# A change to a kernel

A Trainium2 kernel in raw Bass. Each change is traced through the code before it is run; then its result is given, and at the end why.

## The inputs

The reference program's inputs, by name, type and shape:

~~~text
x: float32 [1250, 512]
src: int32 [20000]
dst: int32 [20000]
edge_weight: float32 [20000]
node_vec1: float32 [1250, 1]
L0_gnn_W: float32 [512, 512]
L1_gnn_f_w1: float32 [64, 16]
L1_gnn_f_b1: float32 [16]
L1_gnn_f_w2: float32 [16, 16]
L1_gnn_f_b2: float32 [16]
L1_gnn_s1_w: float32 [4, 16, 512]
L1_gnn_s1_b: float32 [4, 512]
L1_gnn_b1_w: float32 [4, 16, 512]
L1_gnn_b1_b: float32 [4, 512]
L1_gnn_wq: float32 [4, 512, 512]
L1_gnn_bq: float32 [4, 512]
L1_gnn_wk: float32 [4, 512, 512]
L1_gnn_bk: float32 [4, 512]
L1_gnn_wv: float32 [4, 512, 512]
L1_gnn_bv: float32 [4, 512]
L1_gnn_wo: float32 [4, 512, 512]
L1_gnn_bo: float32 [4, 512]
L1_gnn_s2_w: float32 [4, 16, 512]
L1_gnn_s2_b: float32 [4, 512]
L1_gnn_b2_w: float32 [4, 16, 512]
L1_gnn_b2_b: float32 [4, 512]
L1_gnn_m_w1: float32 [4, 512, 512]
L1_gnn_m_b1: float32 [4, 512]
L1_gnn_m_w2: float32 [4, 512, 512]
L1_gnn_m_b2: float32 [4, 512]
L2_gnn_eps: float32 [1]
L2_gnn_W1: float32 [512, 512]
L2_gnn_b1: float32 [512]
L2_gnn_gamma1: float32 [512]
L2_gnn_beta1: float32 [512]
L2_gnn_W2: float32 [512, 512]
L2_gnn_b2: float32 [512]
L2_gnn_gamma2: float32 [512]
L2_gnn_beta2: float32 [512]
L3_gnn_Ws: float32 [8, 512, 64]
L3_gnn_Wb: float32 [8, 64]
L3_gnn_a_w: float32 [8, 128]
L3_gnn_a_b: float32 [8]
~~~

## The kernel

This version passes the check below. Parts that the changes do not touch are left out, as marked.

~~~python
from contextlib import ExitStack
import numpy as np
import concourse.bass as bass
from concourse import mybir
ALU = mybir.AluOpType
ACT = mybir.ActivationFunctionType
AX = mybir.AxisListType
F32 = mybir.dt.float32
F32R = mybir.dt.float32r
BF16 = mybir.dt.bfloat16
F16 = mybir.dt.float16
I32 = mybir.dt.int32
NODES, DIM, EDGES = 1250, 512, 20000
# ... lines 14 to 24 stand in the diff
MASKED = -1.0e30
EPS = 1e-5
LAYERS1, HEADS1, HDIM1 = 4, 4, 128
COND, FREQS = 16, 32
# ... lines 29 to 31 left out
def packer(nc, start):
    at = [start]
    def place(name, shape, dtype):
        size = int(np.prod(shape[1:])) * (2 if dtype in (BF16, F16) else 4)
        t = nc.alloc_sbuf_tensor_at(name, shape, dtype, offset=SBUF_BASE + at[0])
        at[0] += -(-size // 32) * 32
        return t
    return place
def edge_bands(nc, fx, psum, src, dst, weight, count_rows, x):
    with ExitStack() as ctx:
        def sem(name):
            return ctx.enter_context(nc.semaphore(name))
        place = packer(nc, WORK1)
        rows_i = place("edge_rows_int", [128, 2, 2, TILE], I32)
# ... lines 46 to 68 stand in the diff
        count_src, weight_src, ident, ones = fx.count_src, fx.weight_src, fx.ident, fx.ones
        loaded = sem("edges_loaded")
        x_loaded = sem("x_loaded")
        consts = sem("constants_ready")
        floats = sem("edge_floats_ready")
        turned = sem("edges_turned")
        spread = sem("extremes_spread")
        colsok = sem("edge_columns_ready")
# ... lines 77 to 97 stand in the diff
            for a, v in enumerate((src, dst)):
                r = v.rearrange("(t e) -> t e", e=TILE)
                sp.dma_start(rows_i[:, a, 0, :], r[0:128, :]).then_inc(loaded, 16)
                sp.dma_start(rows_i[0:32, a, 1, :], r[128:ETILES, :]).then_inc(loaded, 16)
            r = weight.rearrange("(t e) -> t e", e=TILE)
# ... lines 103 to 118 stand in the diff
            pool.wait_ge(consts, 1)
            pool.affine_select(out=ident[:, :], in_=ident[:, :], compare_op=ALU.not_equal, fill=1.0,
                               base=0, pattern=[[-1, 128]], channel_multiplier=1).then_inc(consts, 1)
# ... lines 122 to 139 stand in the diff
            def step(ins):
                steps[0] += 1
                ins.then_inc(own, 1)
                dve.wait_ge(own, steps[0])
# ... lines 144 to 153 left out
            dve.wait_ge(consts, 6)
            for c, n in ((0, 128), (1, 32)):
                for e in range(2):
                    v.tensor_scalar(ext_b[0:n, e, c, :], ones[0:n, 0:BANDS], ext[0:n, e, c:c + 1], None,
                                    ALU.mult).then_inc(spread, 1)
            v.tensor_copy(ids[:, :], ids_i[:, :])
# ... lines 160 to 175 stand in the diff
            h = hit[0:BANDS]
            step(v.tensor_scalar(h[:, 0, :], high, band_at[0:BANDS, 0:1], None, ALU.is_ge))
            step(v.scalar_tensor_tensor(h[:, 1, :], low, band_at[0:BANDS, 1:2], h[:, 0, :], ALU.is_le, ALU.mult))
            step(v.tensor_tensor(h[:, 0, :], h[:, 1, :], up[0:BANDS, 1, :], ALU.mult))
# ... lines 180 to 187 stand in the diff
            for k in range(2):
                step(v.tensor_copy(row[0:1, k, :], psum[0:1, 5 * BANK + 64 * k:5 * BANK + 64 * k + BANDS]))
            step(v.tensor_tensor(row[0:1, 2, :], row[0:1, 1, :], row[0:1, 0, :], ALU.subtract))
            step(v.memset(row[0:1, 3, :], 1.0))
# ... lines 192 to 227 stand in the diff
            pe.wait_ge(floats, 6)
            for a in range(3):
                pe.transpose(psum[0:TILE, a * BANK:a * BANK + 128], rows_f[:, a, 0, :], ident[:, :]).then_inc(turned, 1)
                pe.transpose(psum[0:TILE, a * BANK + 128:a * BANK + ETILES], rows_f[0:32, a, 1, :],
                             ident[0:32, 0:32]).then_inc(turned, 1)
            pe.wait_ge(spread, 4)
            for e in range(2):
                for c, n in ((0, 128), (1, 32)):
                    pe.matmul(psum[0:BANDS, (3 + e) * BANK + 128 * c:(3 + e) * BANK + 128 * c + n], ext_b[0:n, e, c, :],
                              ident[0:n, 0:n], start=True, stop=True).then_inc(spread, 1)
            pe.wait_ge(spanned, 1)
            for k in range(2):
                mm = pe.matmul(psum[0:1, 5 * BANK + 64 * k:5 * BANK + 64 * k + BANDS], span[0:BANDS, k:k + 1],
                               ident[0:BANDS, 0:BANDS], start=True, stop=True)
# ... lines 242 to 311 stand in the diff
SLOT_A_AT = TURNED_AT + 2 * PLANE
SLOT_B_AT = SLOT_A_AT + PLANE
VALUES_AT = SLOT_B_AT + 4 * 5024
WORK_AT = VALUES_AT + TILES * DIM * 4
WORK_SIZE = 33280
HEADW_AT = WORK_AT + WORK_SIZE
CONDS_AT = HEADW_AT + 8192
FIXED_AT = CONDS_AT + 5024 + 4096 + 4096 + 4096
LAST_AT = WORK_AT + TILES * DIM * 4 + 640
ROW_TAIL = 2 * CHUNKS * DIM * 4
PI = float(np.pi)
class LastWeights:
    def __init__(self, nc):
        place = packer(nc, WORK_AT + TILES * DIM * 4)
# ... lines 326 to 330 left out
        place = packer(nc, LAST_AT)
        self.w_sb = place("projection_weights", [128, CHUNKS, DIM], F32)
        self.row_b = place("projection_bias_row", [128, DIM], F32)
class Fixed:
# ... lines 335 to 340 stand in the diff
        self.tiny = place("log_floor", [128, 1], F32)
        self.stats = place("norm_stats", [128, 2, 6], F32)
        self.moments = place("norm_moments", [128, 2, 2], F32)
# ... lines 344 to 349 left out
        self.nodes = packer(nc, WORK_AT)("nodes", [128, TILES, DIM], F32)
        self.count_src = packer(nc, LOGS_AT)("counts", [128, TILES, WIDE], F32)
        self.count_dst = packer(nc, LOGS_AT)("counts_by_target", [128, TILES, WIDE], F32)
        self.before = packer(nc, HEADW_AT)("layer_input", [128, TILES, DIM], F32)
        self.weight_src = packer(nc, TURNED_AT)("weights", [128, TILES, WIDE], F32)
        self.cond = packer(nc, CONDS_AT)("condition_parts", [96, NODES], F32R)
def wait_apart(eng, fx, sem, value):
    eng.wait_ge(sem, value)
    eng.sem_inc(fx.passed, 1)
def norm_stats(dve, fx, at, rows, own, own_value, var_ready):
    dve.bn_stats(fx.stats[0:TILE, at, :], rows).then_inc(own, 1)
    wait_apart(dve, fx, own, own_value)
    dve.bn_aggr(fx.moments[0:TILE, at, :], fx.stats[0:TILE, at, :]).then_inc(var_ready, 1)
def norm_std(nc, fx, at, std_ready):
    nc.scalar.activation(fx.std[0:TILE, at:at + 1], fx.moments[0:TILE, at, 1:2], ACT.Sqrt,
                         bias=fx.eps[0:TILE, :]).then_inc(std_ready, 1)
def norm_rows(dve, fx, at, out, rows, own, own_value):
    dve.reciprocal(fx.rstd[0:TILE, at:at + 1], fx.std[0:TILE, at:at + 1]).then_inc(own, 1)
    dve.wait_ge(own, own_value)
    return dve.tensor_scalar(out, rows, fx.moments[0:TILE, at, 0:1], fx.rstd[0:TILE, at:at + 1],
                             ALU.subtract, ALU.mult)
def log_counts(dve, counts, logs, scale, ready, own, steps):
    steps[0] += 1
    dve.tensor_scalar(counts, counts, 0.0, MASKED, ALU.is_equal, ALU.mult).then_inc(own, 1)
    dve.wait_ge(own, steps[0])
    dve.scalar_tensor_tensor(counts, logs, scale, counts, ALU.mult, ALU.add).then_inc(ready, 1)
def first_layer(nc, fx, psum, w0, noise, f_w1, f_b1, f_w2, f_b2, bq, bk, b1):
    with ExitStack() as ctx:
        def sem(name):
            return ctx.enter_context(nc.semaphore(name))
        place = packer(nc, TURNED_AT + TILES * WIDE * 4)
        sum_t = place("edge_sums_turned", [128, CHUNKS, NODES], F32)
        w_sb = place("first_weight", [128, CHUNKS, DIM], F32)
        place = packer(nc, VALUES_AT)
# ... lines 384 to 386 left out
        plain = place("condition_plain", [96, NODES], F32)
        logs = packer(nc, WORK_AT + TILES * DIM * 4)("plain_logs", [128, 2, NODES], F32)
        place = packer(nc, HEADW_AT)
# ... lines 390 to 417 left out
        def _(sp):
            sp.wait_ge(zeroed, 2)
            sp.dma_start(phase[:, :], noise.rearrange("n a -> a n").broadcast_to([2 * FREQS, NODES])).then_inc(n_loaded, 16)
# ... lines 421 to 431 left out
        def _(pool):
# ... lines 433 to 436 left out
            pool.iota(lane_i[:, :], [[0, 1]], base=0, channel_multiplier=1).then_inc(zeroed, 1)
        @block.vector
        def _(dve):
            steps = [0]
            def step(ins):
                steps[0] += 1
                ins.then_inc(own, 1)
                dve.wait_ge(own, steps[0])
# ... lines 445 to 469 left out
            for i in range(TILES + 1):
                if i < TILES:
                    row = fx.nodes[0:TILE, i, :]
                    dve.wait_ge(prod, i + 1)
                    dve.scalar_tensor_tensor(row, psum[0:TILE, (6 + i % 2) * BANK:(7 + i % 2) * BANK], 0.0, row,
                                             ALU.max, ALU.add).then_inc(added, 1)
                    dve.wait_ge(added, i + 1)
                    norm_stats(dve, fx, i % 2, row, stat_own, i + 1, var_ready)
                if i >= 1:
                    row = fx.nodes[0:TILE, i - 1, :]
# ... lines 480 to 482 left out
        def _(act):
# ... lines 484 to 489 left out
            nc.scalar.activation(plain[:, :], psum[0:96, 3 * BANK:3 * BANK + NODES], ACT.Identity, bias=fb2[:, :]).then_inc(cond_ready, 1)
# ... lines 491 to 540 left out
def second_layer(nc, fx, psum, spill, count_rows, wq, wk, wv, wo, m1, m2, bv, bo, b2, s1, sb1, t1, tb1, s2, sb2, t2, tb2):
    with ExitStack() as ctx:
        def sem(name):
            return ctx.enter_context(nc.semaphore(name))
        place = packer(nc, TURNED_AT)
        y_h = place("turned_high", [128, CHUNKS, NODES], F32R)
        y_l = place("turned_low", [128, CHUNKS, NODES], F32R)
        place = packer(nc, SLOT_A_AT)
# ... lines 549 to 551 left out
        place = packer(nc, SLOT_B_AT)
        wb = [place(f"slot_b_{p}", [128, CHUNKS, DIM], F32R) for p in ("high", "low")]
        row_b = place("slot_b_bias_row", [128, DIM], F32)
        place = packer(nc, SLOT_B_AT)
        qk = [[place(f"{w}_{p}", [128, NODES], F32R) for p in ("high", "low")] for w in ("queries", "keys")]
        place = packer(nc, VALUES_AT)
# ... lines 558 to 560 left out
        place = packer(nc, WORK_AT + TILES * DIM * 4)
# ... lines 562 to 564 left out
        place = packer(nc, WORK_AT)
# ... lines 566 to 571 left out
        place = packer(nc, CONDS_AT + 5024)
# ... lines 573 to 576 left out
        def sem(name):
            return ctx.enter_context(nc.semaphore("L1_" + name))
# ... lines 579 to 640 left out
        def cols(t):
# ... lines 642 to 646 left out
        def row_scores(dve, scores, i, T, scale):
            p = fx.peak[0:TILE, i % 2]
            dve.tensor_tensor_reduce(prob[0:TILE, i % 2, :], scores, fx.count_src[0:TILE, i, 0:NODES], scale, MASKED,
                                     ALU.add, ALU.max, p[:, 0:1]).then_inc(scored, 1)
            dve.wait_ge(scored, T + 1)
            dve.tensor_scalar(p[:, 1:2], p[:, 0:1], MASKED * 1e-5, -1.0, ALU.max, ALU.mult).then_inc(peaked, 1)
# ... lines 653 to 660 left out
        def _(sp):
# ... lines 662 to 665 left out
            def rows_of(w, b, c):
                return w[bass.ds(b, 1), c * 128:(c + 1) * 128, :].rearrange("a p n -> (a p) n")
            def head_of(w, b, h):
                return w[bass.ds(b, 1), :, h * HDIM1:(h + 1) * HDIM1].rearrange("a (c p) n -> p (a c) n", p=128)
            def condition(b, mats, ph):
                if ph == 1:
                    sp.wait_ge(conds_ready, 2 * b + 1)
                for k, (w, bias) in enumerate(mats):
                    sp.dma_start(raw[0:COND, k, :], w[bass.ds(b, 1)].rearrange("a c n -> (a c) n")).then_inc(raw_loaded, 16)
                    sp.dma_start(raw[COND:COND + 1, k, :], bias[bass.ds(b, 1), :]).then_inc(raw_loaded, 16)
# ... lines 676 to 681 stand in the diff
                    weight(b, i, rows_of(wv, b, i))
                bias_row(row_b, bv, b)
                for i in (0, 1):
                    weight(b, 4 + i, head_of((wq, wk)[i], b, 0))
                sp.wait_ge(y_ready, 20 * b + 10)
                sp.dma_start(spill[bass.ds(b, 1)].rearrange("a (t p) d -> p (a t) d", p=TILE), fx.nodes[0:TILE]).then_inc(x_spilled, 16)
# ... lines 688 to 699 left out
                for k, t in enumerate((0, TILES // 2)):
                    sp.dma_start(fx.nodes[0:TILE, t:t + TILES // 2],
                                 spill[bass.ds(b, 1), t * TILE:(t + TILES // 2) * TILE].rearrange("a (t p) d -> p (a t) d", p=TILE)).then_inc(x_back[k], 16)
# ... lines 703 to 712 left out
            sp.dma_start(fx.count_dst[0:TILE, :, 0:NODES],
                         count_rows[0:NODES, :].rearrange("(t p) s -> p t s", p=TILE)).then_inc(counts_loaded, 16)
# ... lines 715 to 719 left out
        def _(pool):
            def split(b, i, high, low):
# ... lines 722 to 727 left out
                nc.gpsimd.tensor_tensor(low, st, high.bitcast(F32), ALU.subtract).then_inc(w_ready, 1)
            def condition(b, ph):
                if ph == 1:
                    wait_apart(pool, fx, raw_loaded, 64 * (2 * b + ph + 1))
                    nc.gpsimd.tensor_copy(sw[64:96], raw[:, :, :]).then_inc(cond_own, 1)
                    wait_apart(pool, fx, cond_own, 4 * b + 2 * ph + 1)
                    nc.gpsimd.tensor_copy(sw[0:32], raw[:, :, :]).then_inc(cond_own, 1)
# ... lines 735 to 740 stand in the diff
            with pool.Fori(0, LAYERS1) as b:
                condition(b, 0)
                for i in range(4):
                    split(b, i, wa[0][:, i, :], wa[1][:, i, :])
                for i in (0, 1):
                    split(b, 4 + i, hw[:, 0, i], hw[:, 1, i])
                pool.wait_ge(bias_loaded, 48 * b + 16)
                for i in range(TILES + 1):
                    if i < TILES:
                        pool.wait_ge(v_copied, 10 * b + i + 1)
                        nc.gpsimd.tensor_tensor(vf[0:TILE, i % 2, :], vf[0:TILE, i % 2, :], row_b[0:TILE, :],
                                                ALU.add).then_inc(v_sum, 1)
                    if i >= 1:
                        t = i - 1
                        pool.wait_ge(v_high, 10 * b + t + 1)
                        nc.gpsimd.tensor_tensor(v_l[0:TILE, t, :], vf[0:TILE, t % 2, :], v_h[0:TILE, t, :],
                                                ALU.subtract).then_inc(v_low, 1)
                for h in range(HEADS1):
                    for j in range(TILES):
# ... lines 760 to 763 left out
                        nc.gpsimd.tensor_scalar(mass_diag[0:TILE, j % 2, :], fx.ident[0:TILE, 0:TILE],
                                                fx.mass[0:TILE, j, 2:3], None, ALU.mult).then_inc(diagonal, 1)
# ... lines 766 to 773 left out
                for i in range(12, 16):
                    pool.wait_ge(split_high, 24 * b + i + 1)
                    nc.gpsimd.tensor_tensor(wb[1][:, i - 12, :], stage[:, i % 2, :], wb[0][:, i - 12, :].bitcast(F32),
                                            ALU.subtract).then_inc(w_ready, 1)
                pool.wait_ge(bias_loaded, 48 * b + 32)
                for t in range(TILES):
                    if t % (TILES // 2) == 0:
                        pool.wait_ge(x_back[2 * t // TILES], 16 * b + 16)
                    nc.gpsimd.tensor_tensor(fx.nodes[0:TILE, t, :], fx.nodes[0:TILE, t, :], row_b[0:TILE, :],
                                            ALU.add).then_inc(x_biased, 1)
# ... lines 784 to 790 left out
                for t in range(TILES):
                    pool.wait_ge(y_ready, 20 * b + 10 + t + 1)
                    nc.gpsimd.tensor_tensor(fx.nodes[0:TILE, t, :], fx.nodes[0:TILE, t, :], row_a[0:TILE, :],
                                            ALU.add).then_inc(x2_biased, 1)
# ... lines 795 to 797 left out
        def _(pe):
# ... lines 799 to 813 left out
            def rows_product(t, n, weights, split=None, attended=None):
                for c in range(CHUNKS):
                    if split is not None:
                        pe.wait_ge(w_ready, split + c + 1)
# ... lines 818 to 827 left out
            with pe.Fori(0, LAYERS1) as b:
# ... lines 829 to 874 left out
                def turn(h, j):
                    pe.wait_ge(exped, 40 * b + 10 * h + j + 1)
                    for u in range(3):
                        U = 3 * j + u
                        if h > 0 or U >= 3:
                            pe.wait_ge(pt_low, 120 * b + 30 * h + U - 2)
# ... lines 881 to 884 left out
                def mass_on_rows(h, j):
# ... lines 886 to 888 left out
                    pe.matmul(bank(6)[:, cols(j % 2)], fx.ones[0:TILE, :], mass_diag[0:TILE, j % 2, :], start=True,
                              stop=True, skip_group_check=True).then_inc(rows_prod, 1)
# ... lines 891 to 952 left out
        def _(act):
# ... lines 954 to 965 left out
            with act.Fori(0, LAYERS1) as b:
# ... lines 967 to 1002 left out
                for h in range(HEADS1):
                    more = h < HEADS1 - 1
                    for i in range(TILES + 2):
# ... lines 1006 to 1008 left out
                        if 1 <= i <= TILES:
                            j = i - 1
                            for u in range(3):
                                U = 3 * j + u
# ... lines 1013 to 1052 left out
        def _(dve):
# ... lines 1054 to 1080 left out
            with dve.Fori(0, LAYERS1) as b:
# ... lines 1082 to 1109 left out
                for h in range(HEADS1):
                    more = h < HEADS1 - 1
                    for i in range(TILES + 2):
# ... lines 1113 to 1124 left out
                        if 1 <= i <= TILES:
                            j = i - 1
                            for u in range(3):
                                U = 3 * j + u
# ... lines 1129 to 1155 left out
                for n in range(GROUPS):
                    dve.wait_ge(h_rows, 20 * b + 4 * n + 4)
                    at = slice(250 * n, 250 * n + 250)
# ... lines 1159 to 1167 left out
def third_layer(nc, fx, lw, psum, eps, w1, b1, g1, be1, w2, b2, g2, be2, ws, wb, a_w, a_b):
    with ExitStack() as ctx:
        def sem(name):
            return ctx.enter_context(nc.semaphore("L2_" + name))
        before = fx.before
        counts = fx.count_dst
        place = packer(nc, TURNED_AT)
        plane = [place(f"batch_plane_{k}", [128, CHUNKS, NODES], F32) for k in range(2)]
        place = packer(nc, SLOT_A_AT)
# ... lines 1177 to 1191 left out
        def region(c):
            return psum[:, (c % 2) * 3 * BANK:(c % 2) * 3 * BANK + NODES]
# ... lines 1194 to 1224 left out
        def _(dve):
            for i in range(TILES + 1):
                if i < TILES:
                    row = fx.nodes[0:TILE, i, :]
# ... lines 1229 to 1237 left out
                    at = counts[0:TILE, i, i * TILE:(i + 1) * TILE]
                    dve.tensor_tensor(at, at, diagonal[0:TILE, :], ALU.add).then_inc(diag_ready, 1)
                if i >= 1:
                    row = fx.nodes[0:TILE, i - 1, :]
# ... lines 1242 to 1244 left out
            for n in range(2 * CHUNKS):
                k, j = n // CHUNKS, n % CHUNKS
                u = plane[1 - k][:, j, :]
                at = n % 2
# ... lines 1249 to 1262 left out
            for i in range(TILES + 1):
                if i < TILES:
                    row = fx.nodes[0:TILE, i, :]
# ... lines 1266 to 1269 left out
                if i >= 1:
                    row = fx.nodes[0:TILE, i - 1, :]
# ... lines 1272 to 1332 left out
def fourth_layer(nc, fx, lw, psum, count_rows, out):
    with ExitStack() as ctx:
        def sem(name):
            return ctx.enter_context(nc.semaphore("L3_" + name))
        logs = fx.count_dst
        place = packer(nc, TURNED_AT)
# ... lines 1339 to 1342 left out
        after = LAST_AT
        place = packer(nc, after)
# ... lines 1345 to 1349 left out
        place = packer(nc, after + CHUNKS * DIM * 4 + DIM * 4)
        wf = place("projected_rows", [128, 2, DIM], F32)
        wide = place("source_vectors_spread", [128, HEADS3, 128], F32)
        plain = packer(nc, after + 18432)("plain_logs_by_target", [128, 2, NODES], F32)
        loaded, stored = sem("diagonal_loaded"), sem("stored")
# ... lines 1355 to 1364 left out
        half, summed, joined = sem("half_scaled"), sem("halves_joined"), sem("nodes_joined")
        stat_own, var_ready, std_ready = sem("stats_step"), sem("variance_ready"), sem("std_ready")
        rstd_own, normed = sem("rstd_step"), sem("normed")
        def region(c):
            return psum[:, (c % 2) * 3 * BANK:(c % 2) * 3 * BANK + NODES]
        def bank(n):
            return psum[:, n * BANK:(n + 1) * BANK]
        def cols(t):
# ... lines 1373 to 1391 left out
        def _(sp):
            for t in range(TILES):
                at = slice(t * TILE, (t + 1) * TILE)
                sp.dma_start(logs[0:TILE, t, at], count_rows[at, at]).then_inc(loaded, 16)
            parts = ((0, TILES // 2), (TILES // 2, TILES - 2), (TILES - 2, TILES))
# ... lines 1397 to 1403 left out
        def _(pool):
# ... lines 1405 to 1411 left out
            def step(h, i, first, last):
                T = 10 * h + i
                five_back = behind(h, i, 5, first, last)
                if not last:
                    if not first or i >= 2:
                        wait_apart(pool, fx, scored, T - 1)
                    nc.gpsimd.tensor_tensor(offset[0:TILE, i % 2, :], logs[0:TILE, i, 0:NODES],
                                            spread[0:TILE, bass.ds(h, 1), :].rearrange("p a n -> p (a n)"),
                                            ALU.add).then_inc(offset_ready, 1)
                if five_back:
                    hh, j = five_back
                    wait_apart(pool, fx, summed, T - 4)
                    at = fx.nodes[0:TILE, j, bass.ds(hh * HDIM3, HDIM3)]
                    nc.gpsimd.tensor_tensor(at, at, part[0:TILE, j, :], ALU.add).then_inc(joined, 1)
            run_heads(pool, step)
        @block.vector
        def _(dve):
# ... lines 1429 to 1447 left out
            def step(h, i, first, last):
                T = 10 * h + i
                one, two_back, four_back = (behind(h, i, k, first, last) for k in (1, 2, 4))
                p = fx.peak[0:TILE, i % 2]
                if not last:
                    dve.wait_ge(offset_ready, T + 1)
                    wait_apart(dve, fx, bent, T + 1)
                    dve.tensor_tensor_reduce(prob[0:TILE, i % 2, :], prob[0:TILE, i % 2, :], offset[0:TILE, i % 2, :], 1.0,
                                             MASKED, ALU.add, ALU.max, p[:, 0:1]).then_inc(scored, 1)
                if one:
                    m = fx.mass[0:TILE, one[1]]
                    dve.wait_ge(exped, T)
                    dve.tensor_scalar(m[:, 1:2], m[:, 0:1], 1e-30, None, ALU.max).then_inc(mass_own, 1)
                if not last:
                    dve.wait_ge(scored, T + 1)
                    dve.tensor_scalar(p[:, 1:2], p[:, 0:1], MASKED * 1e-5, -1.0, ALU.max, ALU.mult).then_inc(peaked, 1)
                if one:
                    dve.wait_ge(mass_own, T)
                    dve.reciprocal(m[:, 2:3], m[:, 1:2]).then_inc(inverted, 1)
                if four_back:
                    j = four_back[1]
                    dve.wait_ge(half, T - 3)
                    dve.scalar_tensor_tensor(part[0:TILE, j, :], bank(j % 2)[0:TILE, 0:HDIM3], fx.mass[0:TILE, j, 2:3],
                                             part[0:TILE, j, :], ALU.mult, ALU.add).then_inc(summed, 1)
                if two_back:
                    j = two_back[1]
                    for u in range(3):
                        dve.wait_ge(p_high, 3 * T - 5 + u)
                        src, dst = unit_views(bank(BANKS[j % 2][u]), pt[1], u, j)
                        high = unit_views(bank(BANKS[j % 2][u]), pt[0], u, j)[1]
                        dve.tensor_tensor(dst, src, high, ALU.subtract).then_inc(p_low, 1)
            run_heads(dve, step)
            dve.wait_ge(joined, TILES * HEADS3)
            for i in range(TILES + 1):
                if i < TILES:
                    norm_stats(dve, fx, i % 2, fx.nodes[0:TILE, i, :], stat_own, i + 1, var_ready)
                if i >= 1:
                    row = fx.nodes[0:TILE, i - 1, :]
# ... lines 1486 to 1514 left out
            def step(h, i, first, last):
                T = 10 * h + i
                one, two_back, four_back = (behind(h, i, k, first, last) for k in (1, 2, 4))
                if four_back:
                    j = four_back[1]
                    if not first and not last and i >= 4:
                        act.wait_ge(joined, 10 * h if i == TILES - 1 else T - 13)
                    act.wait_ge(inverted, T - 3)
                    act.wait_ge(pv, T - 3)
                    nc.scalar.activation(part[0:TILE, j, :], bank(j % 2)[0:TILE, HDIM3:2 * HDIM3], ACT.Copy,
                                         scale=fx.mass[0:TILE, j, 2:3]).then_inc(half, 1)
                if two_back:
                    j = two_back[1]
                    for u in range(3):
                        act.wait_ge(p_turned, 3 * T - 5 + u)
                        src, dst = unit_views(bank(BANKS[j % 2][u]), pt[0], u, j)
                        nc.scalar.activation(dst, src, ACT.Copy).then_inc(p_high, 1)
                if not last:
                    if i == 0:
                        wait_apart(act, fx, slope_ready, h + 1)
                    nc.scalar.activation(prob[0:TILE, i % 2, :], slope[0:TILE, bass.ds(h % 2, 1), :].rearrange("p a n -> p (a n)"),
                                         ACT.Relu, bias=target[0:TILE, i, bass.ds(h, 1)]).then_inc(bent, 1)
                if one:
                    j = one[1]
                    act.wait_ge(peaked, T)
                    nc.scalar.activation(prob[0:TILE, j % 2, :], prob[0:TILE, j % 2, :], ACT.Exp,
                                         bias=fx.peak[0:TILE, j % 2, 1:2], accum_out=fx.mass[0:TILE, j, 0:1]).then_inc(exped, 1)
                if not last and i == 5:
                    nxt = (h + 1) % HEADS3
                    nc.scalar.activation(slope[0:TILE, bass.ds((h + 1) % 2, 1), :], spread[0:TILE, bass.ds(nxt, 1), :],
                                         ACT.Copy, scale=-0.8).then_inc(slope_ready, 1)
# ... lines 1546 to 1591 left out
            def step(h, i, first, last):
                T = 10 * h + i
                one, two_back = behind(h, i, 1, first, last), behind(h, i, 2, first, last)
                if one:
                    j = one[1]
                    pe.wait_ge(exped, T)
                    if not first or j >= 2:
                        pe.wait_ge(p_low, 3 * T - 6)
                    for u in range(3):
                        for d in range(4 * u, min(4 * u + 4, TILES)):
                            mm = pe.transpose(bank(BANKS[j % 2][u])[0:TILE, cols(d - 4 * u)], prob[0:TILE, j % 2, cols(d)],
                                              fx.ident[0:TILE, 0:TILE])
                        mm.then_inc(p_turned, 1)
                if two_back:
                    hh, j = two_back
                    pe.wait_ge(p_low, 3 * T - 3)
                    if not first or j >= 2:
                        pe.wait_ge(summed, T - 3)
                    for d in range(TILES):
                        both = values[0:TILE, d, bass.ds(hh, 1), :, :].rearrange("p a k n -> p (a k n)")
                        for k in range(2):
                            mm = pe.matmul(bank(j % 2)[0:TILE, 0:2 * HDIM3], pt[k][0:TILE, j % 2, d, :], both,
                                           start=(d == 0 and k == 0), stop=(d == TILES - 1 and k == 1))
                    mm.then_inc(pv, 1)
# ... lines 1616 to 1622 left out
def graph_network(nc, t, out):
    fx = Fixed(nc)
    lw = LastWeights(nc)
    psum = nc.alloc_psum_tensor("psum", [128, 8 * BANK], F32)
    spill = nc.dram_tensor("block_inputs_kept", [LAYERS1, NODES, DIM], F32, kind="Internal").ap()
    count_rows = nc.dram_tensor("counts_kept", [WIDE, NODES], F32, kind="Internal").ap()
# ... lines 1629 to 1655 left out
~~~

## The check

Each version is built for the chip and then run in the instruction-level simulator with its race detector on. The run must end, and the outputs must be finite and agree with the reference within bounds. A version can fail by a data race, a semaphore race, a deadlock, NaN or inf, wrong values, a read of memory that it has not written, or a refusal by the build. The simulator fills memory that was never written with NaN and refuses most reads of bytes that still belong to an earlier tile.

## Change 1, to the kernel above

~~~diff
--- before.py
+++ after.py
@@ -14,11 +14,12 @@
 TILE = 125
 TILES = NODES // TILE
 ETILES = EDGES // TILE
-PAIRS = ETILES // 2
-SETS = 2
+SETS = 4
 BAND = 32
 BANDS = -(-NODES // BAND)
 WIDE = BANDS * BAND
+SPAN = 4
+GROUPS0 = BANDS // SPAN
 CHUNKS = DIM // 128
 BANK = 512
 CUTS = [(0, 512), (512, 1024), (1024, NODES)]
@@ -46,23 +47,23 @@
         rows_w = place("edge_rows_weight", [128, 2, TILE], F32)
         rows_f = place("edge_rows_float", [128, 3, 2, TILE], F32)
         cols = place("edge_columns", [128, 3, ETILES], F32)
-        parts = place("weight_parts", [128, ETILES, 3], BF16)
+        parts = place("unit_and_weight_parts", [128, ETILES, SPAN], BF16)
         rest = place("weight_rest", [128, 2, ETILES], F32)
         tail = packer(nc, HEADW_AT)
         ids_i = tail("node_ids_int", [128, WIDE], I32)
         ids = place("node_ids", [128, WIDE], F16)
-        onehot = place("onehot_source", [128, SETS, 2, NODES], BF16)
-        station = place("onehot_band", [128, SETS, 2, 4, BAND], BF16)
-        bands = place("band_products", [128, 2, NODES], F32)
-        split = tail("band_weight_parts", [128, 2, TILES, 3, BAND], F32)
-        pair = tail("band_weight_pair", [128, 2, TILES, BAND], F32)
+        onehot = place("onehot_source", [128, SETS, NODES], BF16)
+        station = place("onehot_band", [128, SETS, SPAN, BAND], BF16)
+        split = place("band_weight_parts", [128, 2, TILES, 3, BAND], F32)
+        pair = place("band_weight_pair", [128, 2, TILES, BAND], F32)
+        kept = packer(nc, CONDS_AT + 5024)("counts_by_target_rows", [128, 2, NODES], F32)
         ext = place("tile_extremes", [128, 2, 2], F32)
         ext_b = place("tile_extremes_spread", [128, 2, 2, BANDS], F32)
         hit = place("band_meets_tile", [128, 3, ETILES], F32)
         band_at = place("band_start", [128, 2], F32)
         band_at_i = place("band_start_int", [128, 1], I32)
-        up = place("pair_number_up", [128, 2, ETILES], F32)
-        up_i = place("pair_number_int", [128, ETILES], I32)
+        up = place("tile_number_up", [128, 2, ETILES], F32)
+        up_i = place("tile_number_int", [128, ETILES], I32)
         span = place("band_span_columns", [128, 4], F32)
         row = place("band_span_rows", [1, 6, BANDS], F32)
         row_i = place("band_span_registers", [1, 3, BANDS], I32)
@@ -77,21 +78,19 @@
         own = sem("vector_setup_step")
         spanned = sem("spans_turned")
         ready = sem("spans_ready")
-        band_half = sem("onehot_band_plain")
         oh_ready = sem("onehots_ready")
         oh_free = sem("onehots_used")
         band_copied = sem("band_copied")
-        turn = sem("band_turned")
-        unturn = sem("turned_copied")
+        turn = sem("counts_turned")
+        unturn = sem("turned_counts_copied")
         summed = sem("weights_summed")
-        stored = [sem(f"counts_stored_{s}") for s in range(2)]
-        def region(s):
-            return psum[:, s * 3 * BANK:s * 3 * BANK + NODES]
-        def unit(v):
-            return psum[:, (6 + v % 2) * BANK:(7 + v % 2) * BANK]
+        def region(b):
+            return psum[0:TILE, (b % 2) * 3 * BANK:(b % 2) * 3 * BANK + TILES * SPAN * BAND]
+        def unit(u):
+            return psum[:, (6 + u % 2) * BANK:(7 + u % 2) * BANK]
         def load(eng, what, b):
-            return eng.value_load(row_i[0:1, what, bass.ds(b, 1)], min_val=(0, 1, 0)[what],
-                                  max_val=(BANDS + 1) * PAIRS)
+            return eng.value_load(row_i[0:1, what, b:b + 1], min_val=(0, 1, 0)[what],
+                                  max_val=(BANDS + 1) * ETILES)
         block = ctx.enter_context(nc.Block())
         @block.sync
         def _(sp):
@@ -103,16 +102,10 @@
             sp.dma_start(rows_w[:, 0, :], r[0:128, :]).then_inc(loaded, 16)
             sp.dma_start(rows_w[0:32, 1, :], r[128:ETILES, :]).then_inc(loaded, 16)
             sp.dma_start(fx.nodes[0:TILE], x.rearrange("(t p) d -> p t d", p=TILE)).then_inc(x_loaded, 16)
-            def store(i):
-                for s in range(2):
-                    b = 2 * i + s
-                    sp.wait_ge(band_copied, b + 1)
-                    sp.dma_start(count_rows[bass.ds(b * BAND, BAND), :], bands[0:BAND, s, :]).then_inc(stored[s], 16)
-            with sp.Fori(0, BANDS // 2) as i:
-                store(i)
+            for q in range(GROUPS0):
+                sp.wait_ge(unturn, 3 * q + 3)
+                sp.dma_start(count_rows[q * 128:(q + 1) * 128, :], kept[:, q % 2, :]).then_inc(fx.counts_kept[q % 2], 16)
             sp.wait_ge(x_loaded, 16)
-            for s in range(2):
-                sp.wait_ge(stored[s], 16 * (BANDS // 2))
         @block.gpsimd
         def _(pool):
             pool.memset(ident[:, :], 0.0).then_inc(consts, 1)
@@ -122,18 +115,17 @@
             pool.memset(ones[:, :], 1.0).then_inc(consts, 1)
             pool.iota(ids_i[:, :], [[1, WIDE]], base=0, channel_multiplier=0).then_inc(consts, 1)
             pool.iota(band_at_i[:, :], [[0, 1]], base=0, channel_multiplier=BAND).then_inc(consts, 1)
-            pool.iota(up_i[:, :], [[1, PAIRS], [0, 2]], base=0, channel_multiplier=0).then_inc(consts, 1)
-            pool.memset(pair[0:1, 0, 0, 0:1], 0.0).then_inc(summed, 2)
-            pool.wait_ge(summed, 2)
-            with pool.Fori(0, BANDS // 2) as i:
-                for s in range(2):
-                    b = 2 * i + s
-                    pool.wait_ge(unturn, 3 * b + 3)
-                    nc.gpsimd.tensor_tensor(pair[0:TILE, s], split[0:TILE, s, :, 0, :], split[0:TILE, s, :, 1, :],
-                                            ALU.add).then_inc(summed, 1)
-                    pool.wait_ge(summed, 2 * b + 3)
-                    nc.gpsimd.tensor_tensor(weight_src[0:TILE, :, bass.ds(b * BAND, BAND)], pair[0:TILE, s],
-                                            split[0:TILE, s, :, 2, :], ALU.add).then_inc(summed, 1)
+            pool.iota(up_i[:, :], [[1, ETILES]], base=0, channel_multiplier=0).then_inc(consts, 1)
+            for b in range(BANDS):
+                k = b % 2
+                pool.wait_ge(band_copied, 2 * b + 2)
+                if b >= 2:
+                    pool.wait_ge(summed, 2 * b - 2)
+                nc.gpsimd.tensor_tensor(pair[0:TILE, k], split[0:TILE, k, :, 0, :], split[0:TILE, k, :, 1, :],
+                                        ALU.add).then_inc(summed, 1)
+                pool.wait_ge(summed, 2 * b + 1)
+                nc.gpsimd.tensor_tensor(weight_src[0:TILE, :, b * BAND:(b + 1) * BAND], pair[0:TILE, k],
+                                        split[0:TILE, k, :, 2, :], ALU.add).then_inc(summed, 1)
         @block.vector
         def _(dve):
             steps = [0]
@@ -160,16 +152,17 @@
             step(v.tensor_copy(band_at[:, 0:1], band_at_i[:, :]))
             v.tensor_scalar(band_at[:, 1:2], band_at[:, 0:1], float(BAND - 1), None, ALU.add)
             v.tensor_scalar(up[:, 0, :], up_i[:, :], 1.0, None, ALU.add)
-            step(v.tensor_scalar(up[:, 1, :], up_i[:, :], -1.0, float(PAIRS), ALU.mult, ALU.add))
+            step(v.tensor_scalar(up[:, 1, :], up_i[:, :], -1.0, float(ETILES), ALU.mult, ALU.add))
             dve.wait_ge(turned, 6)
             for a in range(3):
                 step(v.tensor_copy(cols[0:TILE, a, :], psum[0:TILE, a * BANK:a * BANK + ETILES]))
             w, r = cols[0:TILE, 2, :], rest[0:TILE]
-            step(v.tensor_copy(parts[0:TILE, :, 0], w))
-            step(v.tensor_tensor(r[:, 0, :], w, parts[0:TILE, :, 0], ALU.subtract))
-            step(v.tensor_copy(parts[0:TILE, :, 1], r[:, 0, :]))
-            step(v.tensor_tensor(r[:, 1, :], r[:, 0, :], parts[0:TILE, :, 1], ALU.subtract))
-            step(v.tensor_copy(parts[0:TILE, :, 2], r[:, 1, :]))
+            v.memset(parts[0:TILE, :, 0], 1.0)
+            step(v.tensor_copy(parts[0:TILE, :, 1], w))
+            step(v.tensor_tensor(r[:, 0, :], w, parts[0:TILE, :, 1], ALU.subtract))
+            step(v.tensor_copy(parts[0:TILE, :, 2], r[:, 0, :]))
+            step(v.tensor_tensor(r[:, 1, :], r[:, 0, :], parts[0:TILE, :, 2], ALU.subtract))
+            step(v.tensor_copy(parts[0:TILE, :, 3], r[:, 1, :]))
             dve.wait_ge(spread, 8)
             low = psum[0:BANDS, 3 * BANK:3 * BANK + ETILES]
             high = psum[0:BANDS, 4 * BANK:4 * BANK + ETILES]
@@ -180,8 +173,8 @@
             step(v.tensor_tensor(h[:, 2, :], h[:, 1, :], up[0:BANDS, 0, :], ALU.mult))
             step(v.tensor_reduce(span[0:BANDS, 2:3], h[:, 0, :], AX.X, ALU.max))
             step(v.tensor_reduce(span[0:BANDS, 3:4], h[:, 2, :], AX.X, ALU.max))
-            step(v.tensor_scalar(span[0:BANDS, 2:3], span[0:BANDS, 2:3], -1.0, float(PAIRS), ALU.mult, ALU.add))
-            step(v.tensor_scalar(span[0:BANDS, 0:1], span[0:BANDS, 2:3], float(PAIRS - 2), None, ALU.min))
+            step(v.tensor_scalar(span[0:BANDS, 2:3], span[0:BANDS, 2:3], -1.0, float(ETILES), ALU.mult, ALU.add))
+            step(v.tensor_scalar(span[0:BANDS, 0:1], span[0:BANDS, 2:3], float(ETILES - 2), None, ALU.min))
             step(v.tensor_scalar(span[0:BANDS, 2:3], span[0:BANDS, 0:1], 2.0, None, ALU.add))
             v.tensor_tensor(span[0:BANDS, 1:2], span[0:BANDS, 2:3], span[0:BANDS, 3:4], ALU.max).then_inc(spanned, 1)
             dve.wait_ge(spanned, 3)
@@ -192,36 +185,27 @@
             step(v.tensor_tensor_scan(row[0:1, 4, :], row[0:1, 3, :], row[0:1, 2, :], 0.0, ALU.mult, ALU.add))
             step(v.tensor_tensor(row[0:1, 5, :], row[0:1, 4, :], row[0:1, 2, :], ALU.subtract))
             step(v.tensor_tensor(row[0:1, 2, :], row[0:1, 5, :], row[0:1, 0, :], ALU.subtract))
-            step(v.tensor_scalar(row[0:1, 2, :], row[0:1, 2, :], float(PAIRS), None, ALU.add))
+            step(v.tensor_scalar(row[0:1, 2, :], row[0:1, 2, :], float(ETILES), None, ALU.add))
             step(v.tensor_copy(row_i[0:1, 0, :], row[0:1, 5, :]))
             step(v.tensor_copy(row_i[0:1, 1, :], row[0:1, 4, :]))
             step(v.tensor_copy(row_i[0:1, 2, :], row[0:1, 2, :]))
             v.memset(row[0:1, 3, :], 1.0).then_inc(ready, 1)
-            with dve.Fori(0, BANDS // 2) as i:
-                begin = load(dve, 0, 2 * i)
-                for s in range(2):
-                    b = 2 * i + s
-                    end, skew = load(dve, 1, b), load(dve, 2, b)
-                    with dve.Fori(begin, end) as n:
-                        at = n % SETS
-                        t = 2 * nc.s_assert_within(n + PAIRS - skew, 0, PAIRS - 1,
-                                                   skip_runtime_bounds_check_because="n runs over the pairs of the band")
-                        plain = station[0:TILE, bass.ds(at, 1), :, 0, :].rearrange("p a q j -> p (a q) j")
-                        dve.wait_ge(oh_free, n + 1)
-                        v.tensor_tensor(plain, ids[0:TILE, bass.ds(b * BAND, BAND)].unsqueeze(1).broadcast_to([TILE, 2, BAND]),
-                                        cols[0:TILE, 1, bass.ds(t, 2)].unsqueeze(2).broadcast_to([TILE, 2, BAND]),
-                                        ALU.is_equal).then_inc(band_half, 1)
-                        v.tensor_scalar(onehot[0:TILE, bass.ds(at, 1), 0, :], ids[0:TILE, 0:NODES],
-                                        cols[0:TILE, 0, bass.ds(t, 1)], None, ALU.is_equal).then_inc(oh_ready, 1)
-                        dve.wait_ge(band_half, n + 1)
-                        v.tensor_tensor(
-                            station[0:TILE, bass.ds(at, 1), :, 1:4, :].rearrange("p a q k j -> p (a q) k j"),
-                            plain.unsqueeze(2).broadcast_to([TILE, 2, 3, BAND]),
-                            parts[0:TILE, bass.ds(t, 2), :].unsqueeze(3).broadcast_to([TILE, 2, 3, BAND]),
-                            ALU.mult).then_inc(oh_ready, 1)
-                        v.tensor_scalar(onehot[0:TILE, bass.ds(at, 1), 1, :], ids[0:TILE, 0:NODES],
-                                        cols[0:TILE, 0, bass.ds(t + 1, 1)], None, ALU.is_equal).then_inc(oh_ready, 1)
-                    begin = end
+            begin = load(dve, 0, 0)
+            for b in range(BANDS):
+                end, skew = load(dve, 1, b), load(dve, 2, b)
+                with dve.Fori(begin, end) as n:
+                    at = n % SETS
+                    t = nc.s_assert_within(n + ETILES - skew, 0, ETILES - 1,
+                                           skip_runtime_bounds_check_because="n runs over the tiles of the band")
+                    dve.wait_ge(oh_free, n + 1)
+                    v.scalar_tensor_tensor(station[0:TILE, bass.ds(at, 1), :, :].rearrange("p a k j -> p (a k) j"),
+                                           ids[0:TILE, b * BAND:(b + 1) * BAND].unsqueeze(1).broadcast_to([TILE, SPAN, BAND]),
+                                           cols[0:TILE, 1, bass.ds(t, 1)],
+                                           parts[0:TILE, bass.ds(t, 1), :].rearrange("p a k -> p (a k)").unsqueeze(2).broadcast_to([TILE, SPAN, BAND]),
+                                           ALU.is_equal, ALU.mult).then_inc(oh_ready, 1)
+                    v.tensor_scalar(onehot[0:TILE, bass.ds(at, 1), :].rearrange("p a n -> p (a n)"), ids[0:TILE, 0:NODES],
+                                    cols[0:TILE, 0, bass.ds(t, 1)], None, ALU.is_equal).then_inc(oh_ready, 1)
+                begin = end
         @block.tensor
         def _(pe):
             pe.wait_ge(consts, 3)
@@ -242,70 +226,61 @@
                 mm.then_inc(spanned, 1)
             pe.wait_ge(ready, 1)
             pe.wait_ge(oh_free, SETS)
-            def product(s, n, start):
+            def product(b, n, first):
                 at = n % SETS
-                for q in range(2):
-                    pe.wait_ge(oh_ready, 3 * n + 2 + q)
-                    for a, z in CUTS:
-                        mm = pe.matmul(region(s)[:, a:z], station[0:TILE, bass.ds(at, 1), q, :, :].rearrange("p a k j -> p (a k j)"),
-                                       onehot[0:TILE, bass.ds(at, 1), q, a:z], start=start and q == 0, stop=True,
-                                       skip_group_check=True)
+                pe.wait_ge(oh_ready, 2 * n + 2)
+                for k in range(TILES):
+                    mm = pe.matmul(region(b)[:, k * 128:(k + 1) * 128],
+                                   onehot[0:TILE, bass.ds(at, 1), k * TILE:(k + 1) * TILE].rearrange("p a n -> p (a n)"),
+                                   station[0:TILE, bass.ds(at, 1), :, :].rearrange("p a k j -> p (a k j)"),
+                                   start=first and k % 4 == 0, stop=True, skip_group_check=True)
                 mm.then_inc(oh_free, 1)
-            def turn_band(b, s, first):
-                pe.wait_ge(band_copied, b + 1)
+            def turn_group(q):
+                pe.wait_ge(band_copied, 2 * SPAN * (q + 1))
                 for u in range(3):
-                    if u >= 2 or not first:
-                        pe.wait_ge(unturn, 3 * b + u - 1)
+                    U = 3 * q + u
+                    if U >= 2:
+                        pe.wait_ge(unturn, U - 1)
                     for j in range(4 * u, min(4 * u + 4, TILES)):
-                        mm = pe.transpose(unit(s + u)[0:TILE, (j % 4) * 128:(j % 4) * 128 + 128],
-                                          bands[:, s, j * TILE:(j + 1) * TILE], ident[:, :])
+                        mm = pe.transpose(unit(U)[:, (j % 4) * TILE:(j % 4 + 1) * TILE], count_src[0:TILE, j, q * 128:(q + 1) * 128],
+                                          ident[0:TILE, 0:TILE])
                     mm.then_inc(turn, 1)
-            def pair_of(i, first_pair):
-                begin = load(pe, 0, 2 * i)
-                for s in range(2):
-                    end = load(pe, 1, 2 * i + s)
-                    product(s, begin, True)
-                    if s == 1 or not first_pair:
-                        turn_band(2 * i + s - 1, 1 - s, first_pair)
-                    with pe.Fori(begin + 1, end) as n:
-                        product(s, n, False)
-                    begin = end
-            pair_of(0, True)
-            with pe.Fori(1, BANDS // 2) as i:
-                pair_of(i, False)
-            turn_band(BANDS - 1, 1, False)
+            begin = load(pe, 0, 0)
+            for b in range(BANDS):
+                end = load(pe, 1, b)
+                if b >= 2:
+                    pe.wait_ge(band_copied, 2 * b - 2)
+                product(b, begin, True)
+                if b % SPAN == 0 and b > 0:
+                    turn_group(b // SPAN - 1)
+                with pe.Fori(begin + 1, end) as n:
+                    product(b, n, False)
+                begin = end
+            turn_group(GROUPS0 - 1)
         @block.scalar
         def _(act):
             act.wait_ge(consts, 3)
             for k in range(SETS):
-                nc.scalar.activation(bands[0:1, 0, k:k + 1], ones[0:1, 0:1], ACT.Copy).then_inc(oh_free, 1)
+                nc.scalar.activation(split[0:1, 0, 0, 0, k:k + 1], ones[0:1, 0:1], ACT.Copy).then_inc(oh_free, 1)
             act.wait_ge(ready, 1)
-            def copy_units(b, s, wait_sums):
-                if wait_sums:
-                    act.wait_ge(summed, 2 * b)
+            def copy_group(q):
+                if q >= 2:
+                    act.wait_ge(fx.counts_kept[q % 2], 16 * (q // 2))
                 for u in range(3):
-                    act.wait_ge(turn, 3 * b + u + 1)
-                    n = min(4, TILES - 4 * u)
-                    view = unit(s + u)[0:TILE, 0:n * 128].rearrange("p (j k d) -> p j k d", k=4, d=BAND)
-                    nc.scalar.activation(count_src[0:TILE, 4 * u:4 * u + n, bass.ds(b * BAND, BAND)], view[:, :, 0, :],
-                                         ACT.Copy)
-                    nc.scalar.activation(split[0:TILE, s, 4 * u:4 * u + n, :, :], view[:, :, 1:4, :],
-                                         ACT.Copy).then_inc(unturn, 1)
-            def pair_of(i, first_pair):
-                for s in range(2):
-                    b = 2 * i + s
-                    end = load(act, 1, b)
-                    if s == 1 or not first_pair:
-                        copy_units(b - 1, 1 - s, not first_pair)
-                    if not first_pair:
-                        act.wait_ge(stored[s], 16 * i)
-                        act.wait_ge(turn, 3 * b - 3)
-                    act.wait_ge(oh_free, end + SETS)
-                    nc.scalar.activation(bands[:, s, :], region(s), ACT.Copy).then_inc(band_copied, 1)
-            pair_of(0, True)
-            with act.Fori(1, BANDS // 2) as i:
-                pair_of(i, False)
-            copy_units(BANDS - 1, 1, True)
+                    U, n = 3 * q + u, min(4, TILES - 4 * u) * TILE
+                    act.wait_ge(turn, U + 1)
+                    nc.scalar.activation(kept[:, q % 2, 4 * u * TILE:4 * u * TILE + n], unit(U)[:, 0:n], ACT.Copy).then_inc(unturn, 1)
+            for b in range(BANDS):
+                end = load(act, 1, b)
+                if b % SPAN == 0 and b > 0:
+                    copy_group(b // SPAN - 1)
+                act.wait_ge(oh_free, end + SETS)
+                view = region(b).rearrange("p (j k d) -> p j k d", k=SPAN, d=BAND)
+                nc.scalar.activation(count_src[0:TILE, :, b * BAND:(b + 1) * BAND], view[:, :, 0, :], ACT.Copy).then_inc(band_copied, 1)
+                if b >= 2:
+                    act.wait_ge(summed, 2 * b - 2)
+                nc.scalar.activation(split[0:TILE, b % 2], view[:, :, 1:SPAN, :], ACT.Copy).then_inc(band_copied, 1)
+            copy_group(GROUPS0 - 1)
 PLANE = CHUNKS * NODES * 4
 LOGS_AT = 0
 TURNED_AT = LOGS_AT + TILES * WIDE * 4
@@ -335,6 +310,7 @@
     def __init__(self, nc):
         place = packer(nc, FIXED_AT)
         self.passed = nc.alloc_semaphore("waits_passed")
+        self.counts_kept = [nc.alloc_semaphore(f"counts_kept_{k}") for k in range(2)]
         self.ident = place("identity", [128, 128], F32)
         self.ones = place("all_ones", [128, 128], F32)
         self.eps = place("norm_eps", [128, 1], F32)
@@ -676,6 +652,8 @@
             def bias_row(out, v, b):
                 sp.dma_start(out[:, :], v[bass.ds(b, 1), :].broadcast_to([128, DIM])).then_inc(bias_loaded, 16)
             sp.wait_ge(w_ready, 2)
+            for k in range(2):
+                sp.wait_ge(fx.counts_kept[k], 8 * GROUPS0)
             with sp.Fori(0, LAYERS1) as b:
                 condition(b, ((s1, sb1), (t1, tb1)), 0)
                 for i in range(4):
@@ -735,6 +713,8 @@
                 pool.wait_ge(cond_own, 4 * b + 2 * ph + 2)
                 nc.gpsimd.tensor_tensor(sw[32:64], raw[:, :, :], sw[0:32].bitcast(F32), ALU.subtract).then_inc(conds_ready, 1)
                 pool.wait_ge(conds_ready, 2 * b + ph + 1)
+            for k in range(2):
+                pool.wait_ge(fx.counts_kept[k], 8 * GROUPS0)
             pool.memset(raw[:, :, :], 0.0).then_inc(w_ready, 1)
             pool.memset(mass_diag[0:1, 0, 0:1], 0.0).then_inc(w_ready, 1)
             pool.wait_ge(w_ready, 2)
~~~

### Trace

1. The diff in order.
- Constants: `SETS` 2→4, `SPAN = 4`, `GROUPS0 = 10`; `PAIRS` is gone.
- Buffers: `parts` gains a column; `onehot` and `station` are reshaped; `bands` goes; `split` and `pair` move from `tail` to `place`; `kept` is new at `CONDS_AT + 5024`.
- `region` is now 125 rows × 1280 columns; `unit` stays on banks 6 and 7; `load` is static in `b`.
- SP stores 128-row groups on `fx.counts_kept`. Pool sums per band on `band_copied` and `summed`.
- DVE builds `parts`, spans in tiles, and one station and one onehot per `n`.
- PE swaps stationary and moving, with `turn_group`. ACT copies each band twice, with `copy_group`.
- `second_layer` gains waits on `counts_kept` in SP and Pool.

2. Space. From `rows_i` to `row_i` the bytes are 2016+1024+3008+1920+1280+1280+2560+10016+1024+7680+2560+32+640+1920+32+32+1280+640+32+960+480 = 40416, against 39856 before. The value of `WORK1` is left out. `weight_src` ends at 51200+51200 = 102400 and `nodes` begins at `WORK_AT` = 151776, a gap of 49376 bytes; growth is 560. Nothing printed shows an overlap.

3. Does `kept` land on anything live in this block? `CONDS_AT` = 193248, so `kept` spans 198272 to 208272. `ids_i` ends at 185056+5120 = 190176 and `FIXED_AT` = 210560. `nodes` ends at 172256. It is clear here.

4. `kept` after the block. SP no longer waits for its stores before leaving. In `first_layer`, `fx.cond` ends at 193248+5000, below 198272, and `plain_logs` ends at 182256. What it packs at `HEADW_AT` is left out, though the live `cond` bounds that area at 8192 bytes. In `second_layer`, `raw` appears to be among the tensors packed at `CONDS_AT + 5024`; Pool waits 8·10 = 80 on both semaphores before `pool.memset(raw...)`, and SP does so before its first load. Each semaphore gets five stores of 16, so 80 is exact. The later read of `count_rows` on SP follows the same waits.

5. DVE setup. `v.memset(parts[0:TILE, :, 0], 1.0)` has no increment. Is it ordered before its reader? ScalarE and VectorE queues are strict FIFO, and many `step` waits on later DVE instructions stand before the loop. Its neighbour writes column 1, different bytes. Columns 1, 2 and 3 receive the high, middle and low parts, each before it is read back.

6. Spans. `up[:,1]` = 160−t, so its maximum under `hit` gives the first tile; `up[:,0]` = t+1 gives the exclusive end. Start is capped at 158 and end is at least start+2, so a band that meets no tile runs 158 and 159, whose one-hots add zero. `skew` = cum−start+160, hence t = n−cum+start: for band 0, t begins at its own start. Last n is at most 6399, below 41·160 = 6560, and fp32 holds it exactly. Each band has at least two tiles, so `Fori(begin + 1, end)` is never empty.

7. New DVE operands. `ids` becomes [125,4,32], `parts` becomes [125,4,1]→[125,4,32], and the output is [125,4,32]; the scalar is [125,1]. All are in SBUF from partition 0. IDs to 1279 are exact in fp16, and the bf16 outputs are either zero or values already bf16. Two tensor inputs plus one pointer scalar are an ordinary form.

8. Slots. ACT gives four `oh_free`. DVE at n=0 waits 1, at n=3 waits 4, at n=4 waits 5, which needs product 0. PE first waits `oh_free >= 4`, so its increments cannot stand in for ACT's. `oh_ready` gains two per n and PE waits 2n+2: 2 at n=0, 10 at n=4. Slot 0 is rewritten only after its product.

9. Matmul. Stationary is [125,125], moving [125,128], and output `region(b)[:, 128k:128k+128]`. k=0..3 are in the first bank, 4..7 in the second, 8..9 in the third. Does the start flag only at k%4==0 lose data? The Trainium skill's PSUM page says the first flagged matmul clears the bits over the whole bank and its quadrants, and an unflagged one overwrites where clear. All ten outputs cover the same four quadrants. So k=1..3 overwrite on the first tile and add afterwards; no later flag in the band clears them. Sound.

10. Region reuse. At b=2 PE waits `band_copied >= 2`, both copies of band 0; at b=39, 76, through band 37. ACT waits `oh_free >= end + 4`, all products of the band. While ACT reads one region, PE writes the other three banks. Banks 0 to 5 of setup were read before `ready`.

11. `turn_group(0)` runs after `product(4, begin, True)`, waits 8, and reads columns 0..127. Outputs are [128,125] at 0,125,250,375, ending at 500 of 512. U=2 waits `unturn >= 1`; U=29 waits 28, which frees bank 7 from U=27. ACT copies 500, 500, 250 columns after `turn >= U+1`. `kept[r, 125j+p]` equals the count for band row q·128+r and source 125j+p, the old layout. q=9 covers columns to 1279, all written by band 39.

12. Could ACT and PE lock? ACT at b=4 enters `copy_group(0)`; PE's product 4 needs only bands 0..2 copied, and the turn needs band 3, already copied. ACT at q=2 waits `counts_kept[0] >= 16`; SP issued store 0 at `unturn >= 3`. At q=9 it waits 64, stores 1,3,5,7; store 9 is not yet issued. No cycle, and no mixed increments.

13. Split and pair. ACT at b=2 waits `summed >= 2`; at b=39, 76. Pool waits `2b+2` copies, then `2b+1` for the pair sum: all prior increments are required, so none substitutes. ACT's four dummy writes into `split` precede band 0's copy through the `oh_free` wait. Pool touches no PSUM. `consts` still totals 6, matching DVE's wait.

14. Unrolling forty bands makes 81 loads on DVE and 41 on PE and ACT. Register handling is not printed, so this stays a residual risk of refusal. Ends are consumed within the next band.

15. The riskiest new access is `kept` read by a store that outlives its block; `wait_ge(fx.counts_kept[k], 8 * GROUPS0)` closes it in `second_layer`. The bank-wide start flag is closed by `k % 4 == 0`. The forecast is a pass, with the unprinted first-layer placements and register use as what remains.

Verdict before the run: it passes the check (chance of passing: 77 in 100).

### Result

The version passed the check. It also gave the right result on a Trainium2 chip.

## Why change 1 passed

A near version failed with a semaphore race:

~~~text
SemaphoreRace: Activation (I-10691) waits for semaphore $101 counts_kept >= 16, which can be met by SP (I-108) (incremented it to 16) and also by SP (I-110) (incremented it to 32): on hardware the wait may pass after either.
~~~

From that version to this one:

~~~diff
--- before.py
+++ after.py
@@ -105,5 +105,5 @@
             for q in range(GROUPS0):
                 sp.wait_ge(unturn, 3 * q + 3)
-                sp.dma_start(count_rows[q * 128:(q + 1) * 128, :], kept[:, q % 2, :]).then_inc(fx.counts_kept, 16)
+                sp.dma_start(count_rows[q * 128:(q + 1) * 128, :], kept[:, q % 2, :]).then_inc(fx.counts_kept[q % 2], 16)
             sp.wait_ge(x_loaded, 16)
         @block.gpsimd
@@ -234,5 +234,5 @@
                                    onehot[0:TILE, bass.ds(at, 1), k * TILE:(k + 1) * TILE].rearrange("p a n -> p (a n)"),
                                    station[0:TILE, bass.ds(at, 1), :, :].rearrange("p a k j -> p (a k j)"),
-                                   start=first, stop=True, skip_group_check=True)
+                                   start=first and k % 4 == 0, stop=True, skip_group_check=True)
                 mm.then_inc(oh_free, 1)
             def turn_group(q):
@@ -266,5 +266,5 @@
             def copy_group(q):
                 if q >= 2:
-                    act.wait_ge(fx.counts_kept, 16 * (q - 1))
+                    act.wait_ge(fx.counts_kept[q % 2], 16 * (q // 2))
                 for u in range(3):
                     U, n = 3 * q + u, min(4, TILES - 4 * u) * TILE
@@ -311,5 +311,5 @@
         place = packer(nc, FIXED_AT)
         self.passed = nc.alloc_semaphore("waits_passed")
-        self.counts_kept = nc.alloc_semaphore("counts_kept")
+        self.counts_kept = [nc.alloc_semaphore(f"counts_kept_{k}") for k in range(2)]
         self.ident = place("identity", [128, 128], F32)
         self.ones = place("all_ones", [128, 128], F32)
@@ -653,5 +653,6 @@
                 sp.dma_start(out[:, :], v[bass.ds(b, 1), :].broadcast_to([128, DIM])).then_inc(bias_loaded, 16)
             sp.wait_ge(w_ready, 2)
-            sp.wait_ge(fx.counts_kept, 16 * GROUPS0)
+            for k in range(2):
+                sp.wait_ge(fx.counts_kept[k], 8 * GROUPS0)
             with sp.Fori(0, LAYERS1) as b:
                 condition(b, ((s1, sb1), (t1, tb1)), 0)
@@ -713,5 +714,6 @@
                 nc.gpsimd.tensor_tensor(sw[32:64], raw[:, :, :], sw[0:32].bitcast(F32), ALU.subtract).then_inc(conds_ready, 1)
                 pool.wait_ge(conds_ready, 2 * b + ph + 1)
-            pool.wait_ge(fx.counts_kept, 16 * GROUPS0)
+            for k in range(2):
+                pool.wait_ge(fx.counts_kept[k], 8 * GROUPS0)
             pool.memset(raw[:, :, :], 0.0).then_inc(w_ready, 1)
             pool.memset(mass_diag[0:1, 0, 0:1], 0.0).then_inc(w_ready, 1)
~~~

The easiest place to break is the reuse of `kept[:, q % 2, :]`. SP's stores for `q` and `q + 1` can be in flight together, and ACT may refill a half only once the store that read it has landed. ACT's wait is `act.wait_ge(fx.counts_kept[q % 2], 16 * (q // 2))`. At q=2 it asks 16 of semaphore 0. Store 0 gives exactly that, and store 2 cannot be issued yet, because SP first waits `unturn >= 9`, which ACT reaches only after filling group 2. At q=9 it asks 64 of semaphore 1, from stores 1, 3, 5 and 7.

The near version put every store on one `fx.counts_kept` and waited `16 * (q - 1)`. At q=2 that is 16, the value in the message. Stores 0 and 1 may both be issued before it, so either can meet the wait; likely these are SP I-108 and I-110.

The rule comes from the message. The Trainium skill's page on DMA bandwidth and descriptors agrees: two DMAs in flight that share a semaphore can meet a wait before the first has landed, so each in-flight slot needs its own.

The final waits, `8 * GROUPS0` = 80 on each semaphore, take all five stores apiece before Pool's `pool.memset(raw[:, :, :], 0.0)`.

The trace in hindsight. The forecast was right. Step 12 decided it: it separates stores 1, 3, 5 and 7 from store 9 and finds no mixed increments, though step 15 ranks the stores outliving the block above this slot reuse. Step 2 is false in "against 39856 before" and "growth is 560": the old `parts` was 960 bytes and `bands` 10016, so the old sum is 39872 and growth is 544. Step 14 is false in "41 on PE and ACT": PE makes 41 loads, but ACT has no `begin` load and makes 40. The place of `WORK1` (step 2), the first layer's tensors at `HEADW_AT` (step 4) and register use (step 14) rested on left-out lines or a guess; the passing run shows no failure from them.

To carry over. When stores from a two-slot buffer signal completion, check for each slot-reuse wait that no store of the other slot can supply its count, and that the next store of the same slot is held back until after that wait, or at least until after the increments that the wait counts.
